# A change to a kernel

A Trainium2 kernel in raw Bass. Each change is traced through the code before it is run; then its result is given, and at the end why.

## The inputs

From the reference program:

~~~python
kernel_name = 'mk_hybrid_d1_jaxref_r8_8b4b0c'
~~~

The reference program's inputs, by name, type and shape:

~~~text
L0_attn_a_query: float32 [4, 512, 256]
L0_attn_a_key: float32 [2, 256, 256]
L0_attn_a_value: float32 [2, 256, 256]
L0_attn_a_Wqkv: float32 [768, 256]
L0_attn_a_Wproj: float32 [256, 256]
L0_attn_a_bproj: float32 [256]
L0_attn_b_Wq: float32 [256, 2048]
L0_attn_b_Wk: float32 [256, 2048]
L0_attn_b_Wv: float32 [256, 2048]
L0_attn_b_Wb: float32 [256, 16]
L0_attn_b_bb: float32 [16]
L0_attn_b_Wg: float32 [256, 2048]
L0_attn_b_Wo: float32 [2048, 256]
L0_attn_b_qconv_w: float32 [2048, 4]
L0_attn_b_qconv_b: float32 [2048]
L0_attn_b_kconv_w: float32 [2048, 4]
L0_attn_b_kconv_b: float32 [2048]
L0_attn_b_qn_w: float32 [128]
L0_attn_b_qn_b: float32 [128]
L0_attn_b_kn_w: float32 [128]
L0_attn_b_kn_b: float32 [128]
L0_ffn_w1: float32 [256, 256]
L0_ffn_w3: float32 [256, 256]
L0_ffn_w2: float32 [256, 256]
L0_ffn_wr: float32 [8, 256]
~~~

## The kernel

This version passes the check below. Parts that the changes do not touch are left out, as marked.

~~~python
from contextlib import ExitStack
import concourse.bass as bass
from concourse import mybir
F32 = mybir.dt.float32
F32R = mybir.dt.float32r
ALU = mybir.AluOpType
ACT = mybir.ActivationFunctionType
AX = mybir.AxisListType
P = 128
EPS = 1e-5
NB, SEQ, D = 4, 512, 256
KD = D // P
NT = NB * SEQ // P
TPB = SEQ // P
# ... lines 15 to 20 left out
NE = 8
LH, DK, TAPS = 16, 128, 4
LATER = TPB - 1
KEEP = SEQ + LATER * P
def f32(ap):
    return ap.bitcast(F32)
def split_passes(hi_a, lo_a, hi_b, lo_b):
# ... lines 28 to 43 stand in the diff
    def tile_statistics(dve, n):
        dve.bn_stats(stats[:, n, :], x_tok[:, n, :]).then_inc(stats_done, 1)
        dve.wait_ge(stats_done, n + 1)
        dve.bn_aggr(mean_var[:, n, :], stats[:, n, :]).then_inc(aggregated, 1)
    def statistics(dve, g):
        for n in range(g * group, (g + 1) * group):
            dve.bn_stats(stats[:, n, :], x_tok[:, n, :]).then_inc(stats_done, 1)
        for n in range(g * group, (g + 1) * group):
            dve.wait_ge(stats_done, n + 1)
            dve.bn_aggr(mean_var[:, n, :], stats[:, n, :]).then_inc(aggregated, 1)
    def constants(pool):
        pool.memset(minus_half[:], -0.5).then_inc(half_set, 1)
        pool.wait_ge(half_set, 1)
    def deviations(pool, g):
        c = slice(g * group, (g + 1) * group)
        pool.wait_ge(aggregated, (g + 1) * group)
        pool.tensor_scalar(var_eps[:, c], mean_var[:, c, 1], EPS, None, ALU.add).then_inc(eps_added, 1)
        pool.wait_ge(eps_added, g + 1)
        pool.tensor_tensor(rstd[:, c], var_eps[:, c], minus_half[:], ALU.pow).then_inc(rstd_ready, 1)
    def normalise(dve, g):
        dve.wait_ge(rstd_ready, g + 1)
        if g >= depth:
            dve.wait_ge(transposed, KD * (g - depth + 1))
        for t in range(group):
            n = g * group + t
            dve.tensor_scalar(xn[:, g % depth, t, :], x_tok[:, n, :], mean_var[:, n, 0:1], rstd[:, n:n + 1],
                              ALU.subtract, ALU.mult).then_inc(normed, 1)
    def turn(pe, g, k, bank):
        for t in range(group):
            last = pe.transpose(bank[:, t * P:(t + 1) * P], xn[:, g % depth, t, k * P:(k + 1) * P], ident[:])
        last.then_inc(transposed, 1)
    def high(act, g, k, bank):
        act.wait_ge(transposed, KD * g + k + 1)
        act.activation(xn_hi[:, k, g * cols:(g + 1) * cols], bank, ACT.Copy).then_inc(hi_done, 1)
    def low(dve, g, k, bank):
# ... lines 79 to 106 stand in the diff
    chunks = quads * TPB
    max_per_chunk = tiles_per_group // chunks
    tiles_per_quad = tiles_per_group // quads
    lag = 6
    wide_tiles = lag * max_per_chunk
    with ExitStack() as ctx:
        def sb(name, shape, dt=F32):
            return ctx.enter_context(nc.sbuf_tensor(name, shape, dt))
        def psum(name, shape):
            return ctx.enter_context(nc.psum_tensor(name, shape, F32))
        def sem(name):
            return semaphore(name)
        w_raw = ctx_tok[:].rearrange("p b t d -> p (b t d)")[:, 0:KD * 3 * D].rearrange("p (k n) -> p k n", k=KD)
        w_hi = sb("a_w_hi", [P, KD, 3 * D], F32R)
# ... lines 121 to 149 left out
        def last_use(n):
            turns = len(first_scores)
            if n < wide_tiles:
                return n - turns
            return n - 2 if n >= wide_tiles + 2 else max(i for i in range(wide_tiles) if i % turns == n % 2)
# ... lines 155 to 161 left out
            return 6 * 16 * (g // 2 + (0 if g % 2 == 0 and quad == 0 else 1))
        def turned_in(s):
            return s // KD + 1 if s % KD == 0 and s // KD + 1 < NB else 0
# ... lines 165 to 171 stand in the diff
        bias_added = sem("a_bias_added")
        stack_w_loaded, stack_w_hi_done, stack_w_lo_done, parts_set, stack_proj, part_taken, stack_done = (sem(f"a_{s}") for s in ("stack_w_loaded", "stack_w_hi_done", "stack_w_lo_done", "parts_set", "stack_proj", "part_taken", "stack_done"))
        proj_done = sem("a_proj_done")
# ... lines 175 to 193 left out
        block = ctx.enter_context(nc.Block())
        @block.sync
        def _(sp):
            for b in range(NB):
                sp.dma_start(x_tok[:, b * TPB:(b + 1) * TPB, :],
                             x[b].rearrange("(t p) d -> p t d", p=P)).then_inc(x_loaded[b], 16)
                if b == 0:
                    sp.dma_start(stack_raw, w_stack).then_inc(stack_w_loaded, 16)
                    sp.dma_start(w_raw, w_qkv).then_inc(w_qkv_loaded, 16)
            for dst, src in loads:
                sp.dma_start(dst, src).then_inc(w_loaded, 16)
            sp.wait_ge(set_up, 2)
            def restack(g, quad):
                i, hs = g % 2, slice(quad * 2, quad * 2 + 2)
                if g >= 2:
                    sp.wait_ge(scores_t_done, 2 * ((g - 2) * chunks + (quad + 1) * TPB))
                for r, (k_part, q_part) in enumerate(((K_HI, Q_HI), (K_LO, Q_HI), (K_HI, Q_LO))):
                    sp.wait_ge(dense_lo_done if r else dense_hi_done, 2 * g + 2)
# ... lines 212 to 216 left out
            def rows(g, quad):
                i = g % 2
                sp.wait_ge(max_copied, quads * g + quad + 1)
# ... lines 220 to 233 left out
            sp.wait_ge(w_loaded, 16 * len(loads))
        @block.gpsimd
        def _(pool):
            pool.memset(ident[:], 0.0).then_inc(ident_zero, 1)
            pool.wait_ge(ident_zero, 1)
            pool.affine_select(out=ident[:], in_=ident[:], compare_op=ALU.not_equal, fill=1.0, base=0,
                               pattern=[[-1, P]], channel_multiplier=1).then_inc(ident_ready, 1)
            ln.constants(pool)
            for i in range(2):
                pool.memset(f32(k_stack[i]), 1.0).then_inc(set_up, 1)
            ln.deviations(pool, 0)
            pool.wait_ge(ln.normed, TPB)
            for g in range(len(v_tok)):
                pool.memset(v_tok[g][:, :, :, HN:HN + 1], 1.0).then_inc(set_up, 1)
                pool.memset(v_tok[g][:, :, :, HN + 1:SLOT], 0.0).then_inc(set_up, 1)
            for g in range(1, NB):
                ln.deviations(pool, g)
                ln.normalise(pool, g)
            pool.wait_ge(ln.normed, NT)
            pool.wait_ge(w_loaded, 16 * len(loads))
            pool.tensor_tensor(x_tok[:], x_tok[:], bias_rows[:].unsqueeze(1).to_broadcast([P, NT, D]),
                               ALU.add).then_inc(bias_added, 1)
        @block.tensor
        def _(pe):
# ... lines 258 to 294 left out
            def max_scores(g, j):
                slot, t, e, _ = tile_of(j)
# ... lines 297 to 444 left out
        def _(act):
# ... lines 446 to 528 left out
        def _(dve):
# ... lines 530 to 550 left out
            def split_max(g, quad):
# ... lines 552 to 558 left out
                dve.tensor_tensor(max_parts[:, i, quad, :, 1, :], whole, f32(max_parts[:, i, quad, :, 0, :]),
                                  ALU.subtract).then_inc(max_split, 1)
            def normalise(q):
                dve.wait_ge(ctx_t_done, q + 1)
                view = misc[:].rearrange("p (t h e) -> p h t e", t=TPB, h=4)
                dve.reciprocal(rden[:, q % 2, :, :], view[:, :, :, HN]).then_inc(rden_done, 1)
                dve.wait_ge(rden_done, q + 1)
                dve.tensor_tensor(ctx_tok[:, :, :, q * HN:(q + 1) * HN], view[:, :, :, 0:HN],
                                  rden[:, q % 2, :, :].unsqueeze(3).to_broadcast([P, 4, TPB, HN]),
                                  ALU.mult).then_inc(ctx_done, 1)
# ... lines 569 to 579 left out
            dve.tensor_tensor(stack_w_lo[:], stack_raw, f32(stack_w_hi[:]), ALU.subtract).then_inc(stack_w_lo_done, 1)
            ln.low_parts(dve, 0)
            dve.wait_ge(w_hi_ready, 1)
            dve.tensor_tensor(w_lo[:], w_raw, f32(w_hi[:]), ALU.subtract).then_inc(w_lo_ready, 1)
# ... lines 584 to 588 left out
            for slot in range(groups * chunks + lag):
                s, c = slot // chunks, slot % chunks
                projects, ahead = s + 1 < groups, turned_in(s + 1)
# ... lines 592 to 603 left out
                if ahead and c < TPB:
                    if c == 0:
                        dve.wait_ge(x_loaded[ahead], 16)
                    ln.tile_statistics(dve, ahead * TPB + c)
# ... lines 608 to 612 left out
                if c == 0 and s >= 2:
                    normalise(quads * (s - 1) - 1)
                if c == 3 and projects:
                    split_projection(s + 1, 1)
                if c == 4 and s >= 1:
                    normalise(quads * (s - 1))
# ... lines 619 to 631 stand in the diff
        block = ctx.enter_context(nc.Block())
        @block.tensor
        def _(pe):
            def turn(b):
                if b >= 2:
                    pe.wait_ge(lo_done, KD * (b - 1))
                for k in range(KD):
                    for t in range(TPB):
                        last = pe.transpose(turned[b % 2][k][:, t * P:(t + 1) * P],
                                            ctx_tok[:, b, t, k * P:(k + 1) * P], ident[:])
                last.then_inc(turned_done, 1)
            turn(0)
            for b in range(NB):
                if b + 1 < NB:
                    turn(b + 1)
                if b == 0:
                    pe.wait_ge(w_lo_ready, 1)
# ... lines 649 to 654 stand in the diff
                        tok, j = slice((half * 2 + e) * P, (half * 2 + e + 1) * P), 0
                        for k in range(KD):
                            for lhs, rhs in split_passes(ctx_hi[:, b % 2, k, tok], ctx_lo[:, b % 2, k, tok],
# ... lines 658 to 661 left out
        @block.scalar
        def _(act):
            act.activation(w_hi[:], w[:], ACT.Copy).then_inc(w_hi_ready, 1)
            for b in range(NB):
                act.wait_ge(turned_done, b + 1)
                if b >= 2:
# ... lines 668 to 673 stand in the diff
                for k in range(KD):
                    dve.wait_ge(hi_done, KD * b + k + 1)
                    dve.tensor_tensor(ctx_lo[:, b % 2, k, :], turned[b % 2][k][:], f32(ctx_hi[:, b % 2, k, :]),
                                      ALU.subtract).then_inc(lo_done, 1)
            dve.wait_ge(w_hi_ready, 1)
            dve.tensor_tensor(w_lo[:], w[:], f32(w_hi[:]), ALU.subtract).then_inc(w_lo_ready, 1)
            low_parts(0)
            for b in range(NB):
                if b + 1 < NB:
                    low_parts(b + 1)
                for half in range(2):
                    n = 2 * b + half
                    dve.wait_ge(acc_done, n + 1)
# ... lines 687 to 693 stand in the diff
            return ctx.enter_context(nc.sbuf_tensor(f"f_{name}_{tag}", shape, dt))
        def psum(name, shape):
# ... lines 696 to 702 stand in the diff
        rank = sb("rank", [P, NE])
        logits = sb("logits", [P, NT, NE])
        masked = sb("masked", [P, NT, NE])
        same = sb("same", [P, NT, NE])
        ranked = sb("ranked", [P, NT, NE])
        top = sb("top", [P, 2, NT])
        first = sb("first", [P, 2, NT])
        chosen = sb("chosen", [P, 2, NT, NE])
        gap = sb("gap", [P, NT])
        ratio = sb("ratio", [P, NT])
        total = sb("total", [P, NT])
        weight = sb("weight", [P, 2, NT])
        gates = sb("gates", [P, 2, NT, NE])
        slots = sb("slots", [P, NT, SLOT])
# ... lines 717 to 723 stand in the diff
        rows = sums[0:NE, :]
# ... lines 725 to 742 stand in the diff
                sp.dma_start(tokens[:, 1:, :], x_tok[:, 1:, :]).then_inc(stored, 16)
                sp.dma_start(tokens[NE:, 0, :], x_tok[NE:, 0, :]).then_inc(stored, 16)
                sp.wait_ge(rows_added, 1)
                sp.dma_start(tokens[0:NE, 0, :], x_tok[0:NE, 0, :]).then_inc(stored, 16)
# ... lines 747 to 754 stand in the diff
                pool.memset(rank[:, e:e + 1], float(NE - e)).then_inc(rank_set, 1)
            if ahead:
                ahead.split(pool)
        @block.tensor
        def _(pe):
            def router(g):
                tok, j = slice(g * SEQ, (g + 1) * SEQ), 0
                pe.wait_ge(ln.lo_done, KD * (g + 1))
                if g >= 1:
                    pe.wait_ge(router_read, g)
                for k in range(KD):
                    for lhs, rhs in split_passes(w_in_hi[:, k, D:], w_in_lo[:, k, D:], xn_hi[:, k, tok], xn_lo[:, k, tok]):
                        last = pe.matmul(rows, lhs, rhs, start=(j == 0), stop=(j == 3 * KD - 1))
                        j += 1
                last.then_inc(router_done, 1)
            def turn_logits(g):
                pe.wait_ge(router_read, g + 1)
# ... lines 772 to 774 left out
                last.then_inc(logits_done, 1)
            def upper(g, m):
# ... lines 777 to 780 left out
                for k in range(KD):
                    for lhs, rhs in split_passes(w_in_hi[:, k, ch], w_in_lo[:, k, ch],
                                                 xn_hi[:, k, tok], xn_lo[:, k, tok]):
# ... lines 784 to 786 left out
            def middle(n):
# ... lines 788 to 790 left out
                for e in range(2):
                    t = 2 * n + e
                    for k in range(KD):
# ... lines 794 to 804 stand in the diff
                        turn_logits(g)
                    for m in range(KD):
                        upper(g, m)
                    if g + 1 < NB:
# ... lines 809 to 815 stand in the diff
            pe.wait_ge(gates_ready, 1)
            for t in range(NT):
# ... lines 818 to 820 left out
                last = pe.matmul(sums[j * SLOT:(j + 1) * SLOT, 0:D], slots[:, t, :], hidden[:, t, :],
                                 start=(t < P // SLOT), stop=(t >= NT - P // SLOT))
# ... lines 823 to 829 left out
            for k in range(KD):
                last = pe.matmul(rows[:, 0:D], summed_t[:, k, :], w2[:, k, :], start=(k == 0), stop=(k == KD - 1))
# ... lines 832 to 848 stand in the diff
                        act.wait_ge(up_done, g * KD + m + 1)
                        act.activation(hidden_t[:, m, g * SEQ:(g + 1) * SEQ], up[(g * KD + m) % 2][:],
                                       ACT.Silu).then_inc(up_read, 1)
# ... lines 852 to 858 stand in the diff
                            act.wait_ge(gap_ready, 1)
                            act.activation(ratio[:], gap[:], ACT.Exp).then_inc(ratio_ready, 1)
                        act.wait_ge(mid_done, n + 1)
# ... lines 862 to 882 stand in the diff
            dve.wait_ge(rank_set, NE)
            dve.tensor_copy(logits[:], logits_ps).then_inc(route, 1)
            step = 1
            wide = [P, NT, NE]
            for pick in range(2):
                src = logits if pick == 0 else masked
                dve.wait_ge(route, step)
                dve.tensor_reduce(top[:, pick, :], src[:], AX.X, ALU.max).then_inc(route, 1)
                dve.wait_ge(route, step + 1)
                dve.tensor_tensor(same[:], src[:], top[:, pick, :].unsqueeze(2).to_broadcast(wide),
                                  ALU.is_equal).then_inc(route, 1)
                dve.wait_ge(route, step + 2)
                dve.tensor_tensor(ranked[:], same[:], rank[:].unsqueeze(1).to_broadcast(wide),
                                  ALU.mult).then_inc(route, 1)
                dve.wait_ge(route, step + 3)
                dve.tensor_reduce(first[:, pick, :], ranked[:], AX.X, ALU.max).then_inc(route, 1)
                dve.wait_ge(route, step + 4)
                dve.tensor_tensor(chosen[:, pick, :, :], ranked[:], first[:, pick, :].unsqueeze(2).to_broadcast(wide),
                                  ALU.is_equal).then_inc(route, 1)
                step += 5
                if pick == 0:
                    dve.wait_ge(route, step)
                    dve.scalar_tensor_tensor(masked[:], chosen[:, 0, :, :], -3.0e38, logits[:],
                                             ALU.mult, ALU.add).then_inc(route, 1)
                    step += 1
            dve.wait_ge(route, step)
            dve.tensor_tensor(gap[:], top[:, 1, :], top[:, 0, :], ALU.subtract).then_inc(gap_ready, 1)
            dve.wait_ge(ratio_ready, 1)
            dve.tensor_scalar(total[:], ratio[:], 1.0, None, ALU.add).then_inc(route, 1)
            dve.wait_ge(route, step + 1)
            dve.reciprocal(weight[:, 0, :], total[:]).then_inc(route, 1)
            dve.wait_ge(route, step + 2)
            dve.tensor_tensor(weight[:, 1, :], ratio[:], weight[:, 0, :], ALU.mult).then_inc(route, 1)
            dve.wait_ge(route, step + 3)
            for pick in range(2):
                dve.tensor_tensor(gates[:, pick, :, :], chosen[:, pick, :, :],
                                  weight[:, pick, :].unsqueeze(2).to_broadcast(wide), ALU.mult).then_inc(route, 1)
            dve.wait_ge(route, step + 5)
            dve.wait_ge(slots_set, 1)
            dve.tensor_tensor(slots[:, :, 0:NE], gates[:, 0, :, :], gates[:, 1, :, :], ALU.add).then_inc(gates_ready, 1)
            dve.wait_ge(acc_done, 1)
            dve.tensor_copy(summed[:], sums[:, 0:D]).then_inc(summed_ready, 1)
# ... lines 925 to 927 left out
            dve.tensor_tensor(x_tok[0:NE, 0, :], rows[:, 0:D], x_tok[0:NE, 0, :], ALU.add).then_inc(rows_added, 1)
def norm_and_decay(nc, semaphore, w_beta, bias, xn_hi, xn_lo, ident, x_tok, beta_tok, keep_rows):
    with ExitStack() as ctx:
        def sb(name, shape, dt=F32):
            return ctx.enter_context(nc.sbuf_tensor(f"d_{name}", shape, dt))
        def sem(name):
            return semaphore(f"d_{name}")
# ... lines 935 to 940 left out
        turned = ctx.enter_context(nc.psum_tensor("d_turned", [P, NT, LH], F32))
        xt = [[ctx.enter_context(nc.psum_tensor(f"d_xt{k}", [P, P], F32)) for k in range(KD)]]
        ln = layer_norm(nc, ctx, semaphore, "c", x_tok, ident, xn_hi, xn_lo, xt, 1, 1)
        zeros_set, w_hi_ready, w_lo_ready, z_done, beta_done, kept, keep_done, turned_done, copied, written = (
            sem(n) for n in ("zeros_set", "w_hi_ready", "w_lo_ready", "z_done", "beta_done", "kept", "keep_done", "turned_done",
                             "copied", "written"))
        block = ctx.enter_context(nc.Block())
        order = list(range(1, NB)) + [0]
        @block.sync
        def _(sp):
            for i, b in enumerate(order):
                sp.wait_ge(keep_done, i + 1)
                sp.dma_start(keep_rows[:, b, :], keep[:, b, :]).then_inc(written, 16)
            sp.wait_ge(written, 16 * NB)
        @block.gpsimd
        def _(pool):
            pool.memset(zeros[:], 0.0).then_inc(zeros_set, 1)
            ln.constants(pool)
            ln.deviations(pool, 0)
        @block.tensor
        def _(pe):
            def turn(i):
                pe.wait_ge(beta_done, i + 1)
                b = order[i]
                for t in range(TPB):
                    last = pe.transpose(turned[:, b * TPB + t, :], beta_rows[:, b, t * P:(t + 1) * P],
                                        ident[0:LH, 0:LH])
                last.then_inc(turned_done, 1)
            pe.wait_ge(w_hi_ready, 1)
            pe.wait_ge(w_lo_ready, 1)
            for i, b in enumerate(order):
                if b == 0:
                    pe.wait_ge(ln.lo_done, KD)
                tok, j = slice(b * SEQ, (b + 1) * SEQ), 0
                for k in range(KD):
                    for lhs, rhs in split_passes(w_hi[:, k, :], w_lo[:, k, :], xn_hi[:, k, tok], xn_lo[:, k, tok]):
                        last = pe.matmul(z[b][:], lhs, rhs, start=(j == 0), stop=(j == 3 * KD - 1))
                        j += 1
                last.then_inc(z_done, 1)
                if i == 0:
                    ln.transpose(pe, 0)
                else:
                    turn(i - 1)
            turn(NB - 1)
        @block.scalar
        def _(act):
            act.activation(w_hi[:], w_beta[:], ACT.Copy).then_inc(w_hi_ready, 1)
            for i, b in enumerate(order):
                act.wait_ge(z_done, i + 1)
                act.activation(beta_rows[:, b, :], z[b][:], ACT.Sigmoid, bias=bias[:]).then_inc(beta_done, 1)
                if i == 0:
                    ln.high_parts(act, 0)
        @block.vector
        def _(dve):
            dve.wait_ge(w_hi_ready, 1)
            dve.tensor_tensor(w_lo[:], w_beta[:], f32(w_hi[:]), ALU.subtract).then_inc(w_lo_ready, 1)
            ln.statistics(dve, 0)
            ln.normalise(dve, 0)
            ln.low_parts(dve, 0)
            for i, b in enumerate(order):
                dve.wait_ge(beta_done, i + 1)
                dve.tensor_scalar(keep[:, b, 0:SEQ], beta_rows[:, b, :], -1.0, 1.0, ALU.mult, ALU.add).then_inc(kept, 1)
                dve.wait_ge(kept, i + 1)
                if i == 0:
                    dve.wait_ge(zeros_set, 1)
                for t in range(1, TPB):
                    last = dve.tensor_tensor_scan(keep[:, b, SEQ + (t - 1) * P:SEQ + t * P], keep[:, b, t * P:(t + 1) * P],
                                                  zeros[:], 1.0, ALU.mult, ALU.add)
                last.then_inc(keep_done, 1)
            dve.wait_ge(turned_done, NB)
            dve.tensor_copy(beta_tok[:], turned[:]).then_inc(copied, 1)
def split_head_weights(pool, w_raw, w_hi, w_lo, part, hi_done, count, ready):
    pool.tensor_scalar(w_hi[:, :, part, :], w_raw[:, :, part, :], 1.0, 0.0, ALU.mult, ALU.add).then_inc(hi_done, 1)
    pool.wait_ge(hi_done, count)
    pool.tensor_tensor(w_lo[:, :, part, :], w_raw[:, :, part, :], f32(w_hi[:, :, part, :]),
                       ALU.subtract).then_inc(ready, 1)
def first_head_weights(semaphore, w_raw, w_hi, w_lo, wo_hi, wo_lo, wo_raw, w_heads, others):
    loaded, constants_loaded, hi_done, ready, wo_hi_done, wo_ready = (semaphore(n) for n in (
        "first_loaded", "first_constants_loaded", "first_hi_done", "first_ready", "wo_hi_done", "wo_ready"))
    def load(sp):
        sp.dma_start(w_raw[:], w_heads[0]).then_inc(loaded, 16)
        for dst, src in others:
            sp.dma_start(dst, src).then_inc(constants_loaded, 16)
        sp.wait_ge(constants_loaded, 16 * len(others))
    def split(pool):
# ... lines 1026 to 1031 left out
        pool.wait_ge(wo_hi_done, 1)
        pool.tensor_tensor(wo_lo[:], wo_raw[:], f32(wo_hi[:]), ALU.subtract).then_inc(wo_ready, 1)
        pool.wait_ge(wo_ready, 1)
# ... lines 1035 to 1041 stand in the diff
    with ExitStack() as ctx:
        def sb(name, shape, dt=F32):
            return ctx.enter_context(nc.sbuf_tensor(f"l_{name}", shape, dt))
        def psum(name, shape=(P, SEQ)):
            return ctx.enter_context(nc.psum_tensor(f"l_{name}", list(shape), F32))
        def sem(name):
            return semaphore(f"l_{name}")
        Q, K, G, V = range(4)
        SPLIT_AT = range(3, 7)
        w_raw, w_hi, w_lo = head_weights
        wo_hi, wo_lo = wo
# ... lines 1053 to 1059 stand in the diff
        shift = sb("shift", [P, 2, 2 * TPB])
        normed = sb("normed", [P, 2, TPB, DK])
        qk = sb("qk", [P, 2, 2, SEQ])
# ... lines 1063 to 1072 left out
        proj_q, proj_k, proj_gv, turn_q, turn_k, scores, chunks, outp = (psum(n) for n in (
# ... lines 1074 to 1076 left out
        w_loaded, consts_set, w_hi_done, w_ready = (sem(n) for n in (
# ... lines 1078 to 1083 left out
        turned, stats_done, norm_done, returned, qk_ready = (
            (sem(f"{n}_q"), sem(f"{n}_k")) for n in ("turned", "stats_done", "norm_done", "returned", "qk_ready"))
# ... lines 1086 to 1090 left out
        values_done, read_out, gated_done, gated_hi_done, gated_lo_done, out_done, added = (sem(n) for n in (
# ... lines 1092 to 1094 left out
        block = ctx.enter_context(nc.Block())
        def wait(eng, semaphore, count):
            if not isinstance(count, int) or count > 0:
                eng.wait_ge(semaphore, count)
        def wait_apart(eng, semaphore, count):
            wait(eng, semaphore, count)
# ... lines 1101 to 1114 left out
        def _(sp):
            def step(pair, k, u, of):
                wait(sp, decay_done, u - 1)
                wait(sp, q_decayed, u - 1)
                wait(sp, state_done, u - 1)
                b, e = k // 2, k % 2
                row = keep_rows[bass.ds(2 * pair + e, 1), b, :]
                sp.dma_start(keep[:, k % 2, :], row.to_broadcast([P, KEEP])).then_inc(keep_loaded[k % 2], 16)
                if k == 1 and has_next(pair):
                    wait(sp, w_ready, 4 * pair)
                    sp.dma_start(w_raw[:], w_heads[bass.ds(pair + 1, 1)]).then_inc(w_loaded, 16)
            steps(step, 0)
        @block.gpsimd
        def _(pool):
# ... lines 1129 to 1194 left out
        def _(pe):
# ... lines 1196 to 1300 left out
        def _(act):
# ... lines 1302 to 1312 left out
            def normalise(v, k, w):
                m = k % 2
                wait(act, scales_ready, 2 * v + 2)
                wait(act, returned[w], v)
                if w == 1:
                    wait(act, k_scaled, v)
                for t in range(TPB):
                    j = w * TPB + t
                    last = act.activation(normed[:, w, t, :], turn[w][:, t * P:(t + 1) * P], ACT.Identity,
                                          scale=scale[:, m, j:j + 1], bias=shift[:, m, j:j + 1])
                last.then_inc(norm_done[w], 1)
# ... lines 1324 to 1370 left out
        def _(dve):
# ... lines 1372 to 1396 left out
            def step(pair, k, u, of):
# ... lines 1398 to 1407 left out
                if has(u, 1):
                    v, m = u - 1, (k - 1) % 2
                    for w in range(2):
                        wait(dve, turned[w], v + 1)
# ... lines 1412 to 1452 left out
def build(nc, x, w_qkv, w_stack, w_proj, b_proj, w_in, w_mid, w_out, w_beta, b_beta, w_heads, w_o, params, norms, k_norms, out):
    keep_rows = nc.dram_tensor("keep_rows", [LH, NB, KEEP], F32, kind="Internal").ap()
    held = []
    def semaphore(name):
        held.append(nc.alloc_semaphore(name))
        return held[-1]
    with ExitStack() as ctx:
        def sb(name, shape, dt=F32, scope=ctx):
            return scope.enter_context(nc.sbuf_tensor(name, shape, dt))
        x_tok = sb("x_tok", [P, NT, D])
        ident = sb("ident", [P, P])
        xn_hi = sb("xn_hi", [P, KD, NB * SEQ], F32R)
        xn_lo = sb("xn_lo", [P, KD, NB * SEQ], F32R)
        ffn = (sb("w_in_hi", [P, KD, D + NE], F32R), sb("w_in_lo", [P, KD, D + NE], F32R), sb("w3", [P, KD, D]),
# ... lines 1467 to 1480 stand in the diff
            wo = sb("wo_hi", [P, LH, D], F32R, second), sb("wo_lo", [P, LH, D], F32R, second)
            k_norm = sb("k_norm", [P, 2, DK], scope=second)
            par = sb("par", [P, LH, 2 * (TAPS + 1)], scope=second)
            norm = sb("norm", [P, 4], scope=second)
            beta_tok = sb("beta_tok", [P, NT, LH], scope=second)
            with nc.sbuf_tensor("wo_raw", [P, LH, D], F32) as wo_raw:
# ... lines 1487 to 1500 stand in the diff
    from concourse.bass_utils import run_bass_kernel_spmd
    def by_channel(a):
        return np.ascontiguousarray(a.reshape(-1, P, a.shape[-1]).transpose(1, 0, 2))
    a = {k: np.asarray(v) for k, v in inputs.items()}
    qkv = a["L0_attn_a_Wqkv"].reshape(NH // 4, 4, 3, HN, D)
    q, k = (qkv[:, :, i].reshape(NH // 4, 2, 2, HN, D).transpose(0, 2, 3, 1, 4).reshape(D, D) for i in range(2))
    v = qkv[:, :, 2].reshape(D, D)
# ... lines 1508 to 1510 left out
    stacked = np.stack([np.broadcast_to(a[:4 * HN].reshape(2, HN, 2, D).transpose(2, 0, 1, 3)[:, :, None], (2, 2, 4, HN, D))
                        for a in (q, k)]).reshape(4 * P, D)
# ... lines 1513 to 1536 left out
~~~

## The check

Each version is built for the chip and then run in the instruction-level simulator with its race detector on. The run must end, and the outputs must be finite and agree with the reference within bounds. A version can fail by a data race, a semaphore race, a deadlock, NaN or inf, wrong values, a read of memory that it has not written, or a refusal by the build. The simulator fills memory that was never written with NaN and refuses most reads of bytes that still belong to an earlier tile.

## Change 1, to the kernel above

~~~diff
--- before.py
+++ after.py
@@ -28,16 +28,13 @@
     return ((hi_a, hi_b), (hi_a, lo_b), (lo_a, hi_b))
 class Steps:
     pass
-def layer_norm(nc, ctx, semaphore, tag, x_tok, ident, xn_hi, xn_lo, xt, tiles, group, depth=2):
-    cols, turns = group * P, len(xt)
+def layer_norm(nc, ctx, semaphore, tag, x_tok, ident, xn_hi, xn_lo, xt, tiles, group, depth=2, shared=None):
+    cols, turns = group * P, len(xt) if xt else 1
     def sb(name, shape):
         return ctx.enter_context(nc.sbuf_tensor(f"ln_{name}_{tag}", shape, F32))
-    stats = sb("stats", [P, tiles, 6])
-    mean_var = sb("mean_var", [P, tiles, 2])
-    var_eps = sb("var_eps", [P, tiles])
-    rstd = sb("rstd", [P, tiles])
-    minus_half = sb("minus_half", [P, group])
-    xn = sb("xn", [P, depth, group, D])
+    stats, mean_var, var_eps, rstd, minus_half, xn = shared or (
+        sb("stats", [P, tiles, 6]), sb("mean_var", [P, tiles, 2]), sb("var_eps", [P, tiles]), sb("rstd", [P, tiles]),
+        sb("minus_half", [P, group]), sb("xn", [P, depth, group, D]))
     stats_done, aggregated, half_set, eps_added, rstd_ready, normed, transposed, hi_done, lo_done = (
         semaphore(f"ln_{s}_{tag}") for s in ("stats_done", "aggregated", "half_set", "eps_added", "rstd_ready",
                                              "normed", "transposed", "hi_done", "lo_done"))
@@ -79,28 +76,29 @@
         c = slice(g * cols, (g + 1) * cols)
         dve.wait_ge(hi_done, KD * g + k + 1)
         dve.tensor_tensor(xn_lo[:, k, c], bank, f32(xn_hi[:, k, c]), ALU.subtract).then_inc(lo_done, 1)
-    def transpose(pe, g):
+    def transpose(pe, g, banks=None):
+        banks = banks or xt[g % turns]
         if g >= turns:
             pe.wait_ge(lo_done, KD * (g - turns + 1))
         for t in range(group):
             pe.wait_ge(normed, g * group + t + 1)
             for k in range(KD):
-                last = pe.transpose(xt[g % turns][k][:, t * P:(t + 1) * P], xn[:, g % depth, t, k * P:(k + 1) * P], ident[:])
+                last = pe.transpose(banks[k][:, t * P:(t + 1) * P], xn[:, g % depth, t, k * P:(k + 1) * P], ident[:])
                 if t == group - 1:
                     last.then_inc(transposed, 1)
-    def high_parts(act, g):
+    def high_parts(act, g, banks=None):
         for k in range(KD):
-            high(act, g, k, xt[g % turns][k][:])
-    def low_parts(dve, g):
+            high(act, g, k, (banks or xt[g % turns])[k][:])
+    def low_parts(dve, g, banks=None):
         for k in range(KD):
-            low(dve, g, k, xt[g % turns][k][:])
+            low(dve, g, k, (banks or xt[g % turns])[k][:])
     steps = Steps()
     steps.statistics, steps.normalise, steps.low_parts, steps.lo_done = statistics, normalise, low_parts, lo_done
     steps.normed, steps.turn, steps.high, steps.low = normed, turn, high, low
     steps.tile_statistics = tile_statistics
     steps.constants, steps.deviations, steps.transpose, steps.high_parts = constants, deviations, transpose, high_parts
     return steps
-def softmax_attention(nc, semaphore, x, w_qkv, w_stack, loads, bias_rows, x_tok, xn_hi, xn_lo, ident, ctx_tok):
+def softmax_attention(nc, semaphore, x, w_qkv, w_stack, loads, bias_rows, x_tok, xn_hi, xn_lo, ident, ctx_tok, norm_tiles):
     groups = NB * KD
     tiles_per_group = HPG * TPB
     quads = HPG // 4
@@ -165,7 +163,7 @@
         def copied(g):
             return 2 * (g // KD) + 2
         xt = [[scores_t[0][:, k, :] for k in range(KD)]]
-        ln = layer_norm(nc, ctx, semaphore, "a", x_tok, ident, xn_hi, xn_lo, xt, NT, TPB, 1)
+        ln = layer_norm(nc, ctx, semaphore, "a", x_tok, ident, xn_hi, xn_lo, xt, NT, TPB, 2, norm_tiles)
         x_loaded = [sem(f"x_loaded{b}") for b in range(NB)]
         w_qkv_loaded, w_loaded, ident_zero, ident_ready, set_up, w_hi_ready, w_lo_ready = (sem(n) for n in (
             "w_qkv_loaded", "w_loaded", "ident_zero", "ident_ready", "set_up", "w_hi_ready", "w_lo_ready"))
@@ -619,13 +617,15 @@
                 if c == 5 and turned_in(s):
                     ln.low(dve, turned_in(s), 0, misc[:])
             normalise(groups * quads - 1)
-def project_context(nc, semaphore, w, ctx_tok, ident, x_tok):
+def project_context(nc, semaphore, w, ctx_tok, ident, x_tok, ln, w_in):
     with ExitStack() as ctx:
         ctx_hi, ctx_lo = (ctx.enter_context(nc.sbuf_tensor(f"p_ctx_{n}", [P, 2, KD, SEQ], F32R)) for n in ("hi", "lo"))
         w_hi, w_lo = (ctx.enter_context(nc.sbuf_tensor(f"p_w_{n}", [P, KD, D], F32R)) for n in ("hi", "lo"))
         turned = [[ctx.enter_context(nc.psum_tensor(f"p_turned{i}{k}", [P, SEQ], F32)) for k in range(KD)]
                   for i in range(2)]
         acc = [ctx.enter_context(nc.psum_tensor(f"p_acc{i}", [P, 2, D], F32)) for i in range(4)]
+        w_in_raw, w_in_hi, w_in_lo = w_in
+        w_in_hi_done, w_in_lo_done = (semaphore(s) for s in ("p_w_in_hi_done", "p_w_in_lo_done"))
         w_hi_ready, w_lo_ready, turned_done, hi_done, lo_done, acc_done, added = (
             semaphore(s) for s in ("p_w_hi_ready", "p_w_lo_ready", "p_turned_done", "p_hi_done", "p_lo_done",
                                    "p_acc_done", "p_added"))
@@ -649,6 +649,9 @@
                 pe.wait_ge(lo_done, KD * (b + 1))
                 for half in range(2):
                     n = 2 * b + half
+                    if n == 2 * NB - 1:
+                        pe.wait_ge(lo_done, KD * (NB - 1))
+                        ln.transpose(pe, 0, turned[0])
                     if n >= 4:
                         pe.wait_ge(added, n - 3)
                     for e in range(2):
@@ -668,6 +671,14 @@
                     act.wait_ge(acc_done, 2 * (b - 1))
                 for k in range(KD):
                     act.activation(ctx_hi[:, b % 2, k, :], turned[b % 2][k][:], ACT.Copy).then_inc(hi_done, 1)
+                if b == 0:
+                    act.activation(w_in_hi[:], w_in_raw[:], ACT.Copy).then_inc(w_in_hi_done, 1)
+            ln.high_parts(act, 0, turned[0])
+        @block.gpsimd
+        def _(pool):
+            ln.constants(pool)
+            for g in range(2):
+                ln.deviations(pool, g)
         @block.vector
         def _(dve):
             def low_parts(b):
@@ -687,7 +698,18 @@
                     t = b * TPB + half * 2
                     dve.tensor_tensor(x_tok[:, t:t + 2, :], acc[n % 4][:], x_tok[:, t:t + 2, :],
                                       ALU.add).then_inc(added, 1)
-def norm_and_ffn(nc, semaphore, tag, weights, xn_hi, xn_lo, ident, x_tok, w_in=None, ahead=None, out=None):
+                if b == 0:
+                    dve.wait_ge(added, 2)
+                    ln.statistics(dve, 0)
+                elif b == 1:
+                    dve.wait_ge(w_in_hi_done, 1)
+                    dve.tensor_tensor(w_in_lo[:], w_in_raw[:], f32(w_in_hi[:]), ALU.subtract).then_inc(w_in_lo_done, 1)
+                    ln.normalise(dve, 0)
+                elif b == 2:
+                    dve.wait_ge(added, 4)
+                    ln.statistics(dve, 1)
+            ln.low_parts(dve, 0, turned[0])
+def norm_and_ffn(nc, semaphore, tag, weights, xn_hi, xn_lo, ident, x_tok, norm_tiles, ln=None, ahead=None, out=None):
     w_in_hi, w_in_lo, w3, w2 = weights
     with ExitStack() as ctx:
         def sb(name, shape, dt=F32):
@@ -696,7 +718,6 @@
             return ctx.enter_context(nc.psum_tensor(f"f_{name}_{tag}", shape, F32))
         def sem(name):
             return semaphore(f"f_{name}_{tag}")
-        w_in_raw = sb("w_in_raw", [P, KD, D + NE])
         hidden_t = sb("hidden_t", [P, KD, NB * SEQ])
         hidden = sb("hidden", [P, NT, D])
         logit_rows = sb("logit_rows", [NE, 2, SEQ])
@@ -717,7 +738,7 @@
         fold = sb("fold", [P, NE])
         summed = sb("summed", [P, D])
         summed_t = sb("summed_t", [P, KD, NE])
-        xt = [[psum(f"xt{k}", [P, SEQ]) for k in range(KD)]]
+        xt = [psum(f"xt{k}", [P, SEQ]) for k in range(KD)]
         up = [psum(f"up{i}", [P, SEQ]) for i in range(2)]
         mid = [psum(f"mid{i}", [P, 2, D]) for i in range(2)]
         sums = psum("sums", [P, SEQ])
@@ -725,18 +746,18 @@
         turned = psum("turned", [P, (NT + KD) * NE])
         logits_ps = turned[:, 0:NT * NE].rearrange("p (t e) -> p t e", e=NE)
         tail = turned[:, NT * NE:].rearrange("p (k e) -> p k e", e=NE)
-        ln = layer_norm(nc, ctx, semaphore, tag, x_tok, ident, xn_hi, xn_lo, xt, NT, TPB)
-        names = ("w_loaded", "rank_set", "w_hi_ready", "w_lo_ready", "router_done", "router_read", "logits_done", "route",
+        counted, done = (2, 1) if ln else (0, 0)
+        ln = ln or layer_norm(nc, ctx, semaphore, tag, x_tok, ident, xn_hi, xn_lo, None, NT, TPB, 2, norm_tiles)
+        names = ("rank_set", "router_done", "router_read", "logits_done", "route",
                  "gap_ready", "ratio_ready", "gates_ready", "up_done", "up_read", "mid_done", "mid_read", "acc_done",
                  "summed_ready", "tail_done", "tail_read", "rows_done", "rows_added", "stored", "slots_set", "fold_ready")
-        (w_loaded, rank_set, w_hi_ready, w_lo_ready, router_done, router_read, logits_done, route,
+        (rank_set, router_done, router_read, logits_done, route,
          gap_ready, ratio_ready, gates_ready, up_done, up_read, mid_done, mid_read, acc_done,
          summed_ready, tail_done, tail_read, rows_done, rows_added, stored, slots_set, fold_ready) = (sem(n) for n in names)
         block = ctx.enter_context(nc.Block())
         @block.sync
         def _(sp):
             if ahead:
-                sp.dma_start(w_in_raw[:], w_in).then_inc(w_loaded, 16)
                 ahead.load(sp)
             if out is not None:
                 tokens = out.rearrange("b (t p) d -> p (b t) d", p=P)
@@ -747,8 +768,9 @@
                 sp.wait_ge(stored, 48)
         @block.gpsimd
         def _(pool):
-            ln.constants(pool)
-            for g in range(NB):
+            if counted == 0:
+                ln.constants(pool)
+            for g in range(counted, NB):
                 ln.deviations(pool, g)
             pool.memset(slots[:], 0.0).then_inc(slots_set, 1)
             for e in range(NE):
@@ -794,11 +816,10 @@
                         last = pe.matmul(mid[n % 2][:, e, :], hidden_t[:, k, t * P:(t + 1) * P], w3[:, k, :],
                                          start=(k == 0), stop=(k == KD - 1))
                 last.then_inc(mid_done, 1)
-            ln.transpose(pe, 0)
-            if ahead:
-                pe.wait_ge(w_lo_ready, 1)
+            if done == 0:
+                ln.transpose(pe, 0, xt)
             router(0)
-            ln.transpose(pe, 1)
+            ln.transpose(pe, 1, xt)
             for g in range(NB + 1):
                 if g < NB:
                     if g + 1 == NB:
@@ -809,7 +830,7 @@
                         router(g + 1)
                         turn_logits(g)
                     if g + 2 < NB:
-                        ln.transpose(pe, g + 2)
+                        ln.transpose(pe, g + 2, xt)
                 if g >= 1:
                     for half in range(2):
                         middle(2 * (g - 1) + half)
@@ -832,17 +853,15 @@
             last.then_inc(rows_done, 1)
         @block.scalar
         def _(act):
-            if ahead:
-                act.wait_ge(w_loaded, 16)
-                act.activation(w_in_hi[:], w_in_raw[:], ACT.Copy).then_inc(w_hi_ready, 1)
-            ln.high_parts(act, 0)
+            if done == 0:
+                ln.high_parts(act, 0, xt)
             def copy_logits(g):
                 act.wait_ge(router_done, g + 1)
                 if g >= 2:
                     act.wait_ge(logits_done, g - 1)
                 act.activation(logit_rows[:, g % 2, :], rows, ACT.Copy).then_inc(router_read, 1)
             copy_logits(0)
-            ln.high_parts(act, 1)
+            ln.high_parts(act, 1, xt)
             for g in range(NB + 1):
                 if g < NB:
                     for m in range(KD):
@@ -852,7 +871,7 @@
                     if g + 1 < NB:
                         copy_logits(g + 1)
                     if g + 2 < NB:
-                        ln.high_parts(act, g + 2)
+                        ln.high_parts(act, g + 2, xt)
                 if g >= 1:
                     for n in range(2 * (g - 1), 2 * g):
                         if n == NT // 2 - 2:
@@ -862,21 +881,15 @@
                         act.activation(hidden[:, 2 * n:2 * n + 2, :], mid[n % 2][:], ACT.Silu).then_inc(mid_read, 1)
         @block.vector
         def _(dve):
-            if ahead:
-                ln.statistics(dve, 0)
-                dve.wait_ge(w_hi_ready, 1)
-                dve.tensor_tensor(w_in_lo[:], w_in_raw[:], f32(w_in_hi[:]), ALU.subtract).then_inc(w_lo_ready, 1)
-                ln.statistics(dve, 1)
-            else:
-                for g in range(2):
-                    ln.statistics(dve, g)
-            for g in range(NB):
+            for g in range(counted, 2):
+                ln.statistics(dve, g)
+            for g in range(done, NB):
                 ln.normalise(dve, g)
-                if g >= 1:
-                    ln.low_parts(dve, g - 1)
-                if g + 2 < NB:
-                    ln.statistics(dve, g + 2)
-            ln.low_parts(dve, NB - 1)
+                if g >= done + 1:
+                    ln.low_parts(dve, g - 1, xt)
+                if g - done + 2 < NB:
+                    ln.statistics(dve, g - done + 2)
+            ln.low_parts(dve, NB - 1, xt)
             dve.tensor_reduce(fold[:], ident[:].rearrange("p (j e) -> p e j", e=SLOT)[:, 0:NE, :], AX.X,
                               ALU.add).then_inc(fold_ready, 1)
             dve.wait_ge(logits_done, NB)
@@ -1035,7 +1048,7 @@
     steps = Steps()
     steps.load, steps.split = load, split
     return steps
-def linear_attention(nc, semaphore, head_weights, w_heads, wo, par, norm, k_norm, xn_hi, xn_lo, ident, beta_tok, keep_rows, x_tok):
+def linear_attention(nc, semaphore, head_weights, w_heads, wo, par, norm, k_norm, xn_hi, xn_lo, ident, beta_tok, keep_rows, x_tok, norm_tiles):
     PAIRS, BODY = LH // 2, 2 * NB
     UNITS = PAIRS * BODY
     PAIR = 2 * DK
@@ -1053,7 +1066,7 @@
         minus_half = sb("minus_half", [P, 2 * TPB])
         quarter = sb("quarter", [P, 2 * TPB])
         keep = sb("keep", [P, 2, KEEP])
-        conv = sb("conv", [P, 2, 2, SEQ])
+        conv = norm_tiles[-1][:].rearrange("p a t d -> p (a t d)").rearrange("p (a b s) -> p a b s", a=2, b=2)
         stats = sb("stats", [P, 2, 2 * TPB, 6])
         small = sb("small", [P, 8, 2 * TPB])
         scale = sb("scale", [P, 2, 2 * TPB])
@@ -1467,14 +1480,19 @@
                sb("w2", [P, KD, D]))
         beta_w = sb("beta_w", [P, KD, LH])
         beta_bias = sb("beta_bias", [LH, 1])
+        norm_tiles = tuple(sb(f"ln_{n}", shape) for n, shape in (
+            ("stats", [P, NT, 6]), ("mean_var", [P, NT, 2]), ("var_eps", [P, NT]), ("rstd", [P, NT]),
+            ("minus_half", [P, TPB]), ("xn", [P, 2, TPB, D])))
+        ln_b = layer_norm(nc, ctx, semaphore, "b", x_tok, ident, xn_hi, xn_lo, None, NT, TPB, 2, norm_tiles)
         with ExitStack() as first:
             proj_w = sb("proj_w", [P, KD, D], scope=first)
             bias_rows = sb("bias_rows", [P, D], scope=first)
             ctx_tok = sb("ctx_tok", [P, NB, TPB, D], scope=first)
-            loads = ((proj_w[:], w_proj), (bias_rows[:], b_proj.to_broadcast([P, D])), (ffn[3][:], w_out),
+            w_in_raw = sb("w_in_raw", [P, KD, D + NE], scope=first)
+            loads = ((w_in_raw[:], w_in), (proj_w[:], w_proj), (bias_rows[:], b_proj.to_broadcast([P, D])), (ffn[3][:], w_out),
                      (ffn[2][:], w_mid), (beta_w[:], w_beta), (beta_bias[:], b_beta))
-            softmax_attention(nc, semaphore, x, w_qkv, w_stack, loads, bias_rows, x_tok, xn_hi, xn_lo, ident, ctx_tok)
-            project_context(nc, semaphore, proj_w, ctx_tok, ident, x_tok)
+            softmax_attention(nc, semaphore, x, w_qkv, w_stack, loads, bias_rows, x_tok, xn_hi, xn_lo, ident, ctx_tok, norm_tiles)
+            project_context(nc, semaphore, proj_w, ctx_tok, ident, x_tok, ln_b, (w_in_raw, *ffn[:2]))
         with ExitStack() as second:
             head_raw = sb("head_raw", [P, KD, 4, 2 * DK], scope=second)
             head_hi, head_lo = ([sb(f"head_{n}{i}", [P, KD, 4, 2 * DK], F32R, second) for i in range(2)] for n in ("hi", "lo"))
@@ -1487,14 +1505,14 @@
                 ahead = first_head_weights(semaphore, head_raw, head_hi[0], head_lo[0], *wo, wo_raw, w_heads,
                                            ((par[:], params), (norm[:], norms),
                                             (k_norm[:], k_norms.to_broadcast([P, 2, DK])), (wo_raw[:], w_o)))
-                norm_and_ffn(nc, semaphore, "b", ffn, xn_hi, xn_lo, ident, x_tok, w_in, ahead)
+                norm_and_ffn(nc, semaphore, "b", ffn, xn_hi, xn_lo, ident, x_tok, norm_tiles, ln_b, ahead)
             nc.clear_and_free_semaphores(held)
             nc.all_engine_barrier()
             held.clear()
             norm_and_decay(nc, semaphore, beta_w, beta_bias, xn_hi, xn_lo, ident, x_tok, beta_tok, keep_rows)
             linear_attention(nc, semaphore, (head_raw, head_hi, head_lo), w_heads, wo, par, norm, k_norm, xn_hi, xn_lo, ident, beta_tok,
-                             keep_rows, x_tok)
-        norm_and_ffn(nc, semaphore, "d", ffn, xn_hi, xn_lo, ident, x_tok, out=out)
+                             keep_rows, x_tok, norm_tiles)
+        norm_and_ffn(nc, semaphore, "d", ffn, xn_hi, xn_lo, ident, x_tok, norm_tiles, out=out)
 def kernel(**inputs):
     import numpy as np
     import concourse.bacc as bacc
~~~

### Trace

1. Hunks in order.
- `layer_norm` gains `shared`; `xt` may be None, and then `turns` is 1.
- `transpose`, `high_parts` and `low_parts` take `banks`.
- `softmax_attention` takes `norm_tiles`; its "a" norm goes from depth 1 to 2.
- `project_context` takes `ln, w_in` and two semaphores. PE transposes group 0 into `turned[0]` at n = 7. ACT writes `w_in_hi` and the high parts. A Pool block appears. DVE gets statistics 0 and 1, `w_in_lo`, normalise 0 and the low parts.
- `norm_and_ffn` loses `w_in`, `w_in_raw` and three semaphores; `counted, done` skip finished work; `xt` becomes a flat list.
- `linear_attention`: `conv` becomes a view of the shared xn tile.
- `build`: `norm_tiles`, `ln_b`, and `w_in_raw` in the first scope and in `loads`.

2. Python forms. `cols, turns = group * P, len(xt) if xt else 1` parses as a pair with the conditional second. `shared or (...)` allocates nothing when the tuple is given. "c" still passes 10 positional values plus its own `xt`, so it keeps private tiles and `xt[g % turns]`. The two `norm_and_ffn` calls match `norm_tiles, ln=None, ahead=None, out=None`. `w_in` unpacks three names from `(w_in_raw, *ffn[:2])`. Each transpose, high and low call on a norm with `xt` None passes banks: `turned[0]` or `xt`.

3. Softmax with depth 2. Does anything lose order? `normalise(g)` writes `xn[:, g % 2]`, and `turn` reads the same index. Pool g = 1 fills slot 1 with no transposed wait; DVE's g = 0 filled slot 0. g = 2 waits transposed ≥ 2, which is group 0's two turns; g = 3 waits ≥ 4, group 1's. Slot reuse is covered. The normed counts come first from DVE, then from Pool after `pool.wait_ge(ln.normed, TPB)`, so thresholds are met by one sequence. The PE wait before `turn` is in lines left out. The bias add still waits `normed` ≥ 16.

4. `w_in_raw`. Writer: the SP DMA in `loads`, waited in full by `sp.wait_ge(w_loaded, 16 * len(loads))`, now 16 × 7 = 112, and by Pool. First reader: ACT in the next block. All printed waits use `len(loads)`, so the added entry shifts none of them.

5. `project_context`, DVE. After b = 0, added reaches 2 (n = 0, 1 cover tiles 0..3), and `dve.wait_ge(added, 2)` precedes `bn_stats` on those tiles. This wait matters, since the Trainium skill on VectorE says the DRAIN does not make a same-engine read-after-write safe. After b = 1, DVE waits `w_in_hi_done`, incremented by ACT in its b = 0 trip, writes `w_in_lo`, then waits rstd_ready ≥ 1. After b = 2, added ≥ 4 covers tiles 4..7 (n = 2, 3), the tiles of statistics 1. Statistics 1 takes stats_done from 4 to 8.

6. Pool there: `constants` writes `minus_half` and waits; deviations 0 needs aggregated 4, deviations 1 needs 8. Both come from DVE without needing Pool except normalise 0, whose input aggregated 4 is already given. All Pool operands are in SBUF.

7. PE at n = 7. Is `turned[0]` free? It held batches 0 and 2. PE waited lo_done ≥ 8 for b = 3 already, and the new line asks for 6; the low subtract of batch 2 waited on its high copy, so both readers are finished. The transpose waits normed 1..4. `transposed` is raised at t = 3 for k = 0 and k = 1: total 2. PE writes land in issue order, so the count covers the earlier tiles.

8. Cycle check. PE at n = 7 needs DVE's normalise after n = 3, needing acc_done 4, which PE posted earlier. ACT's `high_parts` is last and waits transposed 1, 2. DVE's final `low_parts` comes after n = 7's add; PE's n = 7 matmul needs only added ≥ 4. No cycle. ACT raises `hi_done` of the norm, a different semaphore from the local one, so no counts mix.

9. Bank collisions. `turned[0][0]` and `turned[0][1]` are separate 2 KiB banks; the four `turned` and four `acc` tensors fill 8 banks. ACT reads bank k after PE's last write to it; DVE reads bank k after ACT's copy. While DVE reads k = 0, ACT reads k = 1. Disjoint.

10. `norm_and_ffn` "b": counted 2, done 1. The semaphores continue: stats_done 8, aggregated 8, rstd_ready 2, normed 4, transposed 2, hi_done 2, lo_done 2. `router(0)` waits lo_done ≥ 2: already met. The removed `w_lo_ready` wait: `w_in_lo` was written on DVE before `low_parts(0)`, whose completion raises lo_done to 2, so the same router wait stands behind it.

11. DVE loop by hand, `range(1, 4)`. g = 1: normalise waits rstd_ready 2, writes slot 1, then statistics(2), n = 8..11, waits 9..12. g = 2: normalise waits rstd_ready 3 and transposed ≥ 2, the group 0 turns from the earlier block, then low_parts(1), then statistics(3). g = 3: waits transposed ≥ 4, then low_parts(2); 4 < 4 ends statistics. Last, low_parts(3). Pool runs deviations 2, 3 with aggregated 12 and 16. Every group occurs once.

12. PE and ACT in "b". PE: router 0, transpose 1 (lo_done ≥ 2, normed 5..8), then transposes 2, 3 with lo_done ≥ 4, 6. ACT: copy_logits(0), high 1, then 2, 3. DVE's normalise(3) waits for transpose 1, which needs only normalise(1). No cycle.

13. "d": counted = done = 0. `range(0, 2)` statistics, then g = 0 normalise and statistics 2; g = 1 normalise, low 0, statistics 3; the old order. Fresh semaphores and `constants` again rewrite `minus_half`.

14. Semaphore life. `ln_b`'s nine are in `held`, freed after "b", and `ln_b` is not used afterwards. Two added, three dropped.

15. `conv`: xn is [128, 2, 4, 256], 2048 elements per partition, regrouped to 2 × 2 × 512: exact. Last reader of xn before it: transposes in "b", before `nc.all_engine_barrier()`. "c" has its own xn. "d" rewrites xn before reading it.

16. Space. Shared tiles take 384 + 128 + 64 + 64 + 16 + 8192 = 8848 bytes. Linear attention drops 8192, so +656. "b" drops `w_in_raw`, 2112. Softmax grows by 4096 + 2112 = 6208; its total cannot be formed from the printed lines.

17. Weighing. No count or order breaks. The riskiest new access is the group 0 transpose into `turned[0]`, closed by `pe.wait_ge(lo_done, KD * (NB - 1))`. Remaining doubt is softmax space and the unseen PE waits. A pass is forecast.

Verdict before the run: it passes the check (chance of passing: 85 in 100).

### Result

The version passed the check. It also gave the right result on a Trainium2 chip.

## Why change 1 passed

A near version deadlocked:

~~~text
DeadlockException: Deadlock detected!
simulate(): machine quiescent with 34 timeline(s) still parked — deadlock:
  core 0 I-3747: parked on SemWait { wait: SyncWait { sync_type: semaphore, id: 101, ant_name: Some("ln_aggregated_b"), wait_mode: sem_ge_imm, wait_value: Some(12), wait_reg: None }, receive_overhead_ns: 35 }
  core 0 I-3817: parked on SemWait { wait: SyncWait { sync_type: semaphore, id: 108, ant_name: Some("ln_lo_done_b"), wait_mode: sem_ge_imm, wait_value: Some(4), wait_reg: None }, receive_overhead_ns: 12 }
[cut]
~~~

From that version to this one:

~~~diff
--- before.py
+++ after.py
@@ -888,8 +888,6 @@
                 if g >= done + 1:
                     ln.low_parts(dve, g - 1, xt)
-                if max(g + 2, counted) < NB and g + 2 >= counted:
-                    ln.statistics(dve, g + 2)
-                    if g == done and done == 1:
-                        ln.statistics(dve, 2)
+                if g - done + 2 < NB:
+                    ln.statistics(dve, g - done + 2)
             ln.low_parts(dve, NB - 1, xt)
             dve.tensor_reduce(fold[:], ident[:].rearrange("p (j e) -> p e j", e=SLOT)[:, 0:NE, :], AX.X,
~~~

The easiest break was the DVE loop of `norm_and_ffn` once it starts at `done` = 1 with two groups' statistics already taken. `statistics` waits on absolute counts, `dve.wait_ge(stats_done, n + 1)`, so the groups must be issued in ascending order. This rule comes from the code.

`ln.statistics(dve, g - done + 2)` keeps that order. With `stats_done` at 8, g = 1 runs group 2 (8 to 12, waits 9..12), g = 2 runs group 3 (12 to 16, waits 13..16), and g = 3 fails 4 < 4. For "d", `done` = 0 gives the index g + 2.

In the near version, g = 1 called `ln.statistics(dve, g + 2)`, group 3, before `ln.statistics(dve, 2)`. Four `bn_stats` raise `stats_done` from 8 to 12. The first aggregate then waits for 13, and the same queue holds back group 2. `aggregated` stays at 8.

The message fits: `ln_aggregated_b` at 12 is the Pool wait of `deviations(pool, 2)`. `ln_lo_done_b` at 4 is likely `router(1)`, which precedes `transpose` of group 2 on PE and waits for the same value. The blocked DVE never reaches `low_parts(1)`. DVE's own parked wait is likely in the cut part.

The trace in hindsight. Step 11 decided it: it ran `range(1, 4)` and found group 2 before group 3, with waits 9..12.

Two uses of "only" are false, both harmless. Step 8 says the n = 7 matmul "needs only added ≥ 4"; the `lo_done` wait for 8 at b = 3 and the transposes' `normed` waits also stand before it on PE. Step 12 says transpose 1 "needs only normalise(1)"; it also waits for `lo_done` ≥ 2, already met. The other numbers recount correctly.

Step 3 left the PE wait before `turn`, and step 16 the softmax space, to left-out lines. The pass settles the space, and the check found no fault at `turn`; the chip run gave the right result.

To carry over. When a loop over groups starts later because earlier groups were done elsewhere, list the group index each trip issues and compare it with waits that use absolute counts such as `n + 1`: issued out of order on one queue, the first such wait can block the very increments it needs.
